# A change to a kernel

A Trainium2 kernel in raw Bass. Each change is traced through the code before it is run; then its result is given, and at the end why.

## The inputs

From the reference program:

~~~python
kernel_name = 'mk_lm_tower_d1_tok_ids768_r4_d7879d'
~~~

The reference program's inputs, by name, type and shape:

~~~text
x: int32 [8, 256]
L0_tok_emb_table: float32 [50257, 64]
L0_tok_spos0: float32 [3, 64]
L0_tok_spos1: float32 [3, 64]
L0_attn_gamma_in: float32 [192]
L0_attn_beta_in: float32 [192]
L0_attn_W_in: float32 [192, 768]
L0_attn_conv_w: float32 [384, 3]
L0_attn_conv_b: float32 [384]
L0_attn_x_proj_w: float32 [2, 384, 44]
L0_attn_dt_w: float32 [2, 12, 384]
L0_attn_dt_b: float32 [2, 384]
L0_attn_A_log: float32 [2, 384, 16]
L0_attn_D_skip: float32 [2, 384]
L0_attn_merge_w: float32 [2]
L0_attn_gamma_out: float32 [384]
L0_attn_beta_out: float32 [384]
L0_attn_W_out: float32 [384, 192]
L0_ffn_router_w: float32 [8, 192]
L0_ffn_probe_w: float32 [24, 192]
L0_ffn_router_emb: float32 [8, 24]
L0_ffn_fatigue: float32 [8]
L0_ffn_energy: float32 [8]
L0_ffn_w_fast1: float32 [8, 192, 768]
L0_ffn_w_slow1: float32 [8, 192, 768]
L0_ffn_h_fast1: float32 [8, 192, 768]
L0_ffn_m_gate1: float32 [8]
L0_ffn_b1: float32 [8, 768]
L0_ffn_w_fast2: float32 [8, 768, 192]
L0_ffn_w_slow2: float32 [8, 768, 192]
L0_ffn_h_fast2: float32 [8, 768, 192]
L0_ffn_m_gate2: float32 [8]
L0_ffn_b2: float32 [8, 192]
~~~

## The kernel

This version passes the check below. Parts that the changes do not touch are left out, as marked.

~~~python
import concourse.bass as bass
from concourse import mybir
from contextlib import ExitStack
FP32 = mybir.dt.float32
BF16 = mybir.dt.bfloat16
I32 = mybir.dt.int32
U32 = mybir.dt.uint32
ALU = mybir.AluOpType
ACT = mybir.ActivationFunctionType
AX = mybir.AxisListType
P = 128
BATCH, SEQ = 8, 256
TOK = BATCH * SEQ
TILES = TOK // P
SUB = 64
NPOS = 3
C = 192
KT, KC = 2, C // 2
DI = 384
DB = DI // P
NS = 16
RANK = 12
GT = 512
NG = TOK // GT
TG = GT // P
SG = GT // SEQ
PAIR = 2
UG = 2 * (NS // PAIR)
NU = NG * UG
IG = UG * DB
ITEMS = NG * IG
E, H = 8, 768
HB = H // P
HT = TILES // 2
STATES, C_BUFS = 4, 3
SP = 3
DR = 24
RC = E + DR + 1 + E
EPS = 1e-5
CH_CONV, CH_CB, CH_DTB, CH_ALOG, CH_D = 0, 3, 4, 6, 38
CH = 40
SHIFT = P.bit_length() - 1
TOP = 2
SLOTS = (TOP * TOK - E) // P + E
BATCHES = (0, 2, 8, 16, 24, 32, SLOTS)
HH = H // 2
GATE_W = 2 * TG * DI
class Steps:
    def __init__(self, eng, sem, base=0):
        self.eng, self.sem, self.base, self.n = eng, sem, base, 0
    def __call__(self, ins):
        ins.then_inc(self.sem, 1)
        self.n += 1
    def wait(self):
        self.eng.wait_ge(self.sem, self.base + self.n)
    def then(self, ins):
        self(ins)
        self.wait()
def build(nc, tok, emb, spos, pos, chan, w_in, gb_in, xproj, dt_w, gb_out, w_out, merge, w_route, emb_t,
          energy, fatigue, gates12, b1, b2, wf1, ws1, hf1, wf2, ws2, hf2, gates_dram, b_rows, x_rows, y_rows, out):
    ctx = ExitStack()
    with ctx:
        def sb(name, shape, dt=FP32):
            return ctx.enter_context(nc.sbuf_tensor(name, shape, dt))
        def sem(name):
            return ctx.enter_context(nc.semaphore(name))
# ... lines 67 to 88 left out
        before = sb("before", [P, P])
# ... lines 90 to 115 left out
        ARENA = 44032
        arena = sb("arena", [P, ARENA])
        used = [0]
        def cut(shape, dt=FP32, parts=P):
            n = 1
            for s in shape:
                n *= s
            words = n if dt != BF16 else n // 2
            assert used[0] + words <= ARENA, used[0]
            v = arena[0:parts, used[0]:used[0] + words]
            used[0] += words
            if dt != FP32:
                v = v.bitcast(dt)
            if len(shape) == 2:
                v = v.rearrange("p (a b) -> p a b", b=shape[1])
            if len(shape) == 3:
                v = v.rearrange("p (a b c) -> p a b c", b=shape[1], c=shape[2])
            if len(shape) == 4:
                v = v.rearrange("p (a b c d) -> p a b c d", b=shape[1], c=shape[2], d=shape[3])
            return v
        u_all = [cut([DB, GT]) for _ in range(NG)]
        y_all = [m.rearrange("p a b -> p (a b)").rearrange("p (t d) -> p t d", d=DI) for m in u_all]
        temps = used[0]
        dt_all = [[cut([DB, GT]) for _ in range(2)] for _ in range(NG)]
        bt = cut([TILES, 2 * NS])
        fronts = used[0]
        c_bc = [None] + [cut([PAIR, GT]) for _ in range(C_BUFS - 1)]
        decay = [[cut([PAIR, GT]) for _ in range(DB)] for _ in range(2)]
        state = [cut([PAIR, GT]) for _ in range(STATES)]
        xt = [cut([PAIR, TG, DI]) for _ in range(2)]
        dtu_t = [[ln_flat[:, TG * DI * d:TG * DI * (d + 1)].rearrange("p (t c) -> p t c", t=TG) for d in range(2)],
                 [cut([TG, DI]) for _ in range(2)]]
        dtu = cut([DB, GT])
        c_bc[0] = cut([PAIR, GT])
        scan_end = used[0]
        dtu_at = scan_end - PAIR * GT - DB * GT
        used[0] = temps
        conv = [cut([DB, GT]) for _ in range(2)]
        sz = [cut([TG, DI]) for _ in range(2)]
        gate_in = [cut([2, TG, DI]) for _ in range(2)]
        used[0] = fronts
        w_in_sb = cut([KT, 2 * DI], parts=KC)
        pos_sb = cut([2, C])
        spos_sb = cut([2, NPOS, SUB])
        w_probe = cut([C], parts=DR)
        w_x = cut([DB, P])
        dt_w_sb = cut([DI], parts=64)
        gb_out_sb = cut([2, DI])
        after_params = used[0]
        rows = cut([TILES, SUB])
# ... lines 166 to 172 left out
        used[0] = after_params
        lb = [cut([GT]) for _ in range(2)]
        sp_pos, sp_e, sp_w = zip(*[[cut([DB, GT]) for _ in range(3)] for _ in range(SP)])
        assert used[0] <= dtu_at, (used[0], dtu_at)
        used[0] -= 3 * DB * GT
        xn = [cut([TG, C]) for _ in range(2)]
        xn_t = [cut([KT, GT], parts=KC) for _ in range(2)]
        used[0] = 0
        slot_rows = cut([SLOTS, C])
        slot_flat = slot_rows.rearrange("p a b -> p (a b)")
        HOT_B, HOT_A = TOP * TILES * P // 2, TOP * TILES * SLOTS
        PART = TOP * TILES // 4
# ... lines 185 to 203 left out
        def y_back(g):
            return w2_flat[:, TG * TOP * C * g:TG * TOP * C * (g + 1)].rearrange("p (t c) -> p t c", t=TG)
        LATE = E // 2
        used[0] = w1_at + LATE * KT * H
        gate_even, gate_odd = (cut([2, TG, DI]) for _ in range(2))
        assert used[0] <= w2_at
        used[0] = temps
        gate_back = [cut([2, TG, DI]), gate_odd, gate_even, gate_odd]
        used[0] = w2_at + LATE * HB * C
        y_t = [cut([DB, GT]) for _ in range(2)]
        x_g = [cut([TG, C]) for _ in range(2)]
        assert used[0] <= w2_at + E * HB * C
        x_g_t = [ln_flat[0:KC, KT * GT * i:KT * GT * (i + 1)].rearrange("p (k t) -> p k t", k=KT) for i in range(2)]
        h_pos = [ln_flat[:, H * i:H * i + H] for i in range(2)]
        h_t = [ln_flat[:, H * (2 + i):H * (3 + i)].rearrange("p (a b) -> p a b", b=P) for i in range(2)]
# ... lines 219 to 224 left out
        where_f, slot_f, place_f = (cut([TOP, TILES]) for _ in range(3))
        where_i, slot_i, place_i = (cut([TOP, TILES], I32) for _ in range(3))
        past = cut([SLOTS, E], parts=1)
        past_n = cut([SLOTS], parts=1)
        slot_expert = cut([SLOTS], I32, parts=1)
        cnt_i, cnt_s = (cut([E], I32) for _ in range(2))
        n_slots, end_slot, base_row = (cut([E]) for _ in range(3))
        held = cut([SLOTS])
        empty = cut([SLOTS])
        empty_s = cut([SLOTS])
        src_2 = cut([SLOTS], I32)
        src_row = cut([SLOTS], I32)
        dst_row = cut([SLOTS], I32)
        ps = ctx.enter_context(nc.psum_tensor("ps", [P, 8, 512], FP32))
        Y, X_BANK, T_BANK = 0, 3, 7
        y_ps = ps[:, Y:Y + DB, :].rearrange("p a b -> p (a b)")
        s_tok = sem("tokens_loaded")
        s_front = sem("front_loaded")
        s_par = sem("params_loaded")
        s_rows = [sem("rows_gathered_0"), sem("rows_gathered_1")]
        s_ln_in = sem("layer_norm_variance_ready")
        s_rstd_in = sem("layer_norm_rstd_ready")
        s_ident = sem("ident_ready")
        s_setup_v = sem("setup_vector")
        v_step = sem("vector_step")
        a_step = sem("scalar_step")
        p_step = sem("pool_step")
        s_sel_d = sem("select_logits_ready")
        s_sel_e = sem("select_exp_ready")
        s_sel_w = sem("select_weights_ready")
        s_cp = sem("row_copied")
# ... lines 256 to 269 left out
        s_bt_ps = sem("b_transposed")
        s_bt = sem("b_t_ready")
        s_dtu = sem("dtu_product_ready")
        s_dtu_ps = sem("dtu_transposed")
        s_dtu_t = sem("dtu_t_ready")
        s_dt_ps = sem("dt_product")
        s_pos = sem("softplus_pos_ready")
# ... lines 277 to 282 left out
        s_gate_in = sem("gate_terms_ready")
        s_gate_st = [sem("gate_terms_stored_0"), sem("gate_terms_stored_1")]
        s_gate_ld = [sem(f"gate_terms_loaded_{i}") for i in range(4)]
        s_c_st = [sem("c_rows_stored_0"), sem("c_rows_stored_1")]
        s_c_ld = [sem(f"c_broadcast_loaded_{i}") for i in range(C_BUFS)]
        s_dt = sem("dt_ready")
        s_skip = sem("skip_diagonals_ready")
        s_w_out = sem("w_out_loaded")
        s_yv = sem("y_left_banks")
        s_added = sem("layer_output_added")
        s_ln2 = sem("expert_norm_variance_ready")
        s_rstd2 = sem("expert_norm_rstd_ready")
        s_rstd_y = sem("y_norm_rstd_ready")
        s_ln_y = sem("y_norm_variance_ready")
        s_xt_a = sem("x_t_scaled_by_scalar")
        s_x_ps = sem("x_in_banks")
        s_edge = sem("decay_edges_zeroed")
        s_decay = sem("decay_ready")
        s_scan = sem("scan_done")
        s_mul = sem("c_multiplied")
        s_sum = sem("y_summed")
        s_yn = sem("y_normed")
        s_yt_ps = sem("y_transposed")
        s_yt = sem("y_t_ready")
        s_o_ps = sem("out_product")
        s_xg = sem("x_g_ready")
        s_xg_ps = sem("x_g_transposed")
        s_xg_t = sem("x_g_t_ready")
        s_r_ps = sem("router_product")
        s_r = sem("router_sums_kept")
        s_nrm = sem("norms_summed")
# ... lines 314 to 323 left out
        s_w1 = sem("first_weights_ready")
        s_w2 = sem("second_weights_ready")
        s_scaled = sem("second_outputs_scaled")
        s_bias = sem("bias_row_loaded")
        s_xs = [sem("expert_inputs_stored_0"), sem("expert_inputs_stored_1")]
        s_hots = sem("hots_ready")
        s_cnt = sem("counts_product")
        s_place = sem("places_ready")
        s_held = sem("held_product")
        s_src = sem("source_rows_ready")
        s_dst = sem("slot_tables_ready")
        s_gather = sem("slot_gather_done")
        s_slot_in = sem("slots_gathered")
        s_one = sem("bias_ones_ready")
        s_xc = sem("slot_input_copied")
        s_xt_ps = sem("slot_input_transposed")
        s_xt = sem("slot_input_t_ready")
        s_h_ps = sem("hidden_product")
        s_hr = sem("hidden_relu")
        s_ht_ps = sem("hidden_transposed")
        s_h = sem("hidden_ready")
        s_o2 = sem("expert_product")
        s_y = sem("slot_output_ready")
        s_scatter = sem("slot_scatter_done")
        s_back = [sem(f"outputs_back_{i}") for i in range(4)]
        s_final = sem("group_final")
        s_esq = sem("embedding_squared")
        s_rset = sem("router_setup_product")
        s_wr = sem("router_weights_ready")
        s_store = sem("stored")
        s_passed = sem("waits_passed")
        FRONT_LOADS, PAR_LOADS = 2, 22
        DT_BANK = 2
        c_rows = b_rows
        def unit_of(u):
            g, r = divmod(u, UG)
            return g, r // 2, r % 2
        def alone(eng):
            eng.sem_inc(s_passed, 1)
        block = ctx.enter_context(nc.Block())
        @block.sync
        def _(sp):
            sp.dma_start(tok_sb[:], tok).then_inc(s_tok, 16)
            sp.dma_start(spos_sb.rearrange("p a b c -> p (a b c)"), spos.to_broadcast([P, 2 * NPOS * SUB])).then_inc(s_front, 16)
            sp.dma_start(pos_sb, pos).then_inc(s_front, 16)
            sp.wait_ge(s_setup_v, 1)
            loads = [(chan_sb[:], chan), (w_in_sb, w_in), (gb_in_sb[:], gb_in),
                     (dt_w_sb[0:RANK, :], dt_w[0]), (dt_w_sb[32:32 + RANK, :], dt_w[1]),
                     (merge_sb[:], merge.to_broadcast([P, 2])),
                     (gb_out_sb.rearrange("p a b -> p (a b)"), gb_out.to_broadcast([P, 2 * DI]))]
            for d in range(2):
                loads.append((row_scale[64 + NS * d:64 + NS * (d + 1), :], merge[:, d:d + 1].to_broadcast([NS, 1])))
                for at, first, n in ((32 * d, 0, RANK), (64 + NS * d, RANK, NS), (96 + NS * d, RANK + NS, NS)):
                    loads.append((w_x[:, :, at:at + n], xproj[:, d, :, first:first + n]))
            loads += [(w_route_sb[:, :, 0:E + DR], w_route), (emb_t_sb[:], emb_t[0:DR, 0:E]), (w_probe, emb_t[0:DR, E:E + C]),
                      (energy_sb[:], energy.to_broadcast([P, E])), (fatigue_sb[:], fatigue.to_broadcast([P, E])),
                      (mg_sb[:].rearrange("p a b -> p (a b)"), gates12.to_broadcast([P, 2 * E])),
                      (b2_sb[:], b2)]
            assert len(loads) == PAR_LOADS, len(loads)
# ... lines 383 to 387 left out
            for g in range(NG):
                sp.wait_ge(s_lb, g + 1)
                for d in range(2):
                    sp.dma_start(c_rows[d, NS * g:NS * (g + 1), :], lb[g % 2][96 + NS * d:96 + NS * (d + 1), :]).then_inc(s_c_st[g % 2], 16)
            def load_c(u):
                g, pair, d = unit_of(u)
                first = NS * g + PAIR * pair
                sp.dma_start(c_bc[u % C_BUFS].rearrange("p n t -> p (n t)"),
                             c_rows[d, first:first + PAIR, :].rearrange("(o n) t -> o (n t)", o=1).to_broadcast([P, PAIR * GT])).then_inc(s_c_ld[u % C_BUFS], 16)
            for i in range(2):
                sp.wait_ge(s_c_st[i], 32 * NG // 2)
# ... lines 399 to 408 left out
            def load_first(e):
                for k, src in enumerate((wf1, ws1, hf1)):
                    sp.dma_start(raw1[k], src[bass.ds(e, 1), :, :, :].rearrange("e p a b -> (e p) a b")).then_inc(s_raw1, 16)
            def load_second(e):
                for k, src in enumerate((wf2, ws2, hf2)):
                    sp.dma_start(raw2[k], src[bass.ds(e, 1), :, :, :].rearrange("e p a b -> (e p) a b")).then_inc(s_raw2, 16)
# ... lines 415 to 423 left out
            for g in range(NG):
                sp.dma_start(y_back(g), y_rows[TOP * GT * g:TOP * GT * (g + 1), :].rearrange("(t p k) c -> p t (k c)", p=P, k=TOP)).then_inc(s_back[g], 16)
            for g in range(NG):
                sp.wait_ge(s_final, g + 1)
                sp.dma_start(out[GT * g:GT * (g + 1), :].rearrange("(t p) c -> p t c", p=P), resid[:, TG * g:TG * (g + 1), :]).then_inc(s_store, 16)
            sp.wait_ge(s_store, 16 * NG)
        @block.gpsimd
        def _(pool):
# ... lines 432 to 484 left out
            def combine(e):
                for raw, w, parts, row, loaded, made in ((raw1, w1, KC, 0, s_raw1, s_w1), (raw2, w2, P, 1, s_raw2, s_w2)):
                    f, s, h = (m.rearrange("p a b -> p (a b)") for m in raw)
                    n = w.shape[2] * w.shape[3]
                    flat = w.rearrange("p e a b -> p (e a b)")[0:parts]
                    pool.wait_ge(loaded, 48 * (e + 1))
                    st.then(g_.tensor_tensor(s, s, mg_sb[0:parts, row, e:e + 1].to_broadcast([parts, n]), ALU.mult))
                    st.then(g_.tensor_tensor(s, s, f, ALU.add))
                    g_.tensor_tensor(flat[:, n * e:n * (e + 1)], s, h, ALU.add).then_inc(made, 1)
            def gather(first, end):
                for s in range(first, end):
                    g_.indirect_dma_start(out=slot_rows[:, s, :], out_offset=None, in_=x_rows,
                                          in_offset=bass.IndirectOffsetOnAxis(ap=src_row[:, s:s + 1].bitcast(U32), axis=0)).then_inc(s_gather, 16)
# ... lines 498 to 510 left out
            for s in range(SLOTS):
                pool.wait_ge(s_y, s + 2)
                g_.indirect_dma_start(out=y_rows, out_offset=bass.IndirectOffsetOnAxis(ap=dst_row[:, s:s + 1].bitcast(U32), axis=0),
                                      in_=slot_rows[:, s, :], in_offset=None).then_inc(s_scatter, 16)
            pool.wait_ge(s_scatter, 16 * SLOTS)
        @block.vector
        def _(dve):
# ... lines 518 to 525 left out
            def moments(src, t0, n, m, done):
                for t in range(n):
                    st(v.bn_stats(stats[:, t0 + t, :], src(t)))
                st.wait()
                for t in range(n):
                    last = v.bn_aggr(m[:, t0 + t, :], stats[:, t0 + t, :])
                last.then_inc(done, 1)
            def newton(t0, n, m, root):
                var, r, a, b = m[:, t0:t0 + n, 1], root[:, t0:t0 + n], nt1[:, t0:t0 + n], nt2[:, t0:t0 + n]
                st.then(v.tensor_tensor(a, r, r, ALU.mult))
                st.then(v.scalar_tensor_tensor(b, var, EPS, a, ALU.add, ALU.mult))
                st.then(v.tensor_scalar(a, b, -0.5, 1.5, ALU.mult, ALU.add))
                st.then(v.tensor_tensor(r, r, a, ALU.mult))
            def select(h):
                half = slice(HT * h, HT * (h + 1))
                dve.wait_ge(s_rows[h], 16 * HT)
                six = rows[:, half, 0:2 * NPOS].rearrange("p t (i k) -> p t i k", k=NPOS)
                st.then(v.tensor_reduce(sel_m[:, half], six, AX.X, ALU.max))
                v.tensor_tensor(sel_d[:, half], six, sel_m[:, half].unsqueeze(3).to_broadcast([P, HT, 2, NPOS]), ALU.subtract).then_inc(s_sel_d, 1)
                dve.wait_ge(s_sel_e, h + 1)
                st.then(v.tensor_reduce(sel_s[:, half], sel_e[:, half], AX.X, ALU.add))
                st.then(v.reciprocal(sel_r[:, half], sel_s[:, half]))
                v.tensor_tensor(sel_w[:, half], sel_e[:, half], sel_r[:, half].unsqueeze(3).to_broadcast([P, HT, 2, NPOS]), ALU.mult).then_inc(s_sel_w, 1)
                dve.wait_ge(s_sel_w, h + 1)
                dve.wait_ge(s_front, 16 * FRONT_LOADS)
            def mix_in(h, i):
                half = slice(HT * h, HT * (h + 1))
                dst = ln_in[:, half, SUB * (i + 1):SUB * (i + 2)]
                for k in range(NPOS):
                    o = dst if k == 0 else mix[0]
                    st.then(v.tensor_tensor(o, spos_sb[:, i:i + 1, k, :].to_broadcast([P, HT, SUB]),
                                            sel_w[:, half, i, k:k + 1].to_broadcast([P, HT, SUB]), ALU.mult))
                    if k:
                        st.then(v.tensor_tensor(dst, dst, mix[0], ALU.add))
            def embed(h):
                half = slice(HT * h, HT * (h + 1))
                dve.wait_ge(s_cp, h + 1)
                st.then(v.scalar_tensor_tensor(
                    resid[:, half, :].rearrange("p (b t) c -> p b (t c)", t=2), ln_in[:, half, :].rearrange("p (b t) c -> p b (t c)", t=2),
                    float(C) ** 0.5, pos_sb.rearrange("p t c -> p (t c)").unsqueeze(1).to_broadcast([P, BATCH // 2, 2 * C]),
                    ALU.mult, ALU.add))
                moments(lambda t: resid[:, HT * h + t, :], HT * h, HT, mv, s_ln)
            def norm_twice(h):
                half = slice(HT * h, HT * (h + 1))
                dve.wait_ge(s_rstd, h + 1)
                newton(HT * h, HT, mv, rs)
                st.then(v.tensor_tensor(nt1[:, half], rs[:, half], rs[:, half], ALU.mult))
                v.tensor_tensor(mv2[:, half, 1], mv[:, half, 1], nt1[:, half], ALU.mult).then_inc(s_ln_in, 1)
                for t in range(HT * h, HT * (h + 1)):
                    last = v.tensor_scalar(ln_in[:, t, :], resid[:, t, :], mv[:, t, 0:1], rs[:, t:t + 1], ALU.subtract, ALU.mult)
                last.then_inc(s_lnin, 1)
                dve.wait_ge(s_lnin, h + 1)
                dve.wait_ge(s_rstd_in, h + 1)
                newton(HT * h, HT, mv2, rs2)
            def norm_in(g):
                if g >= 2:
                    dve.wait_ge(s_xn_ps, g - 1)
                for t in range(TG):
                    i = g * TG + t
                    last = v.tensor_scalar(xn[g % 2][:, t, :], ln_in[:, i, :], rs2[:, i:i + 1], None, ALU.mult)
                last.then_inc(s_xn, 1)
# ... lines 587 to 637 left out
            def correction(n):
                w, e = sp_w[n % SP], sp_e[n % SP]
                dve.wait_ge(s_e, n + 1)
                st.then(v.tensor_scalar(w, e, 1.0, None, ALU.add))
                v.scalar_tensor_tensor(w, w, -1.0, e, ALU.add, ALU.subtract).then_inc(s_c, 1)
            def dt_sum(n):
                dt = dt_all[n // 2][n % 2]
                dve.wait_ge(s_l, n + 1)
                dve.wait_ge(s_rc, n + 1)
                v.tensor_tensor(dt, sp_pos[n % SP], dt, ALU.add).then_inc(s_dt, 1)
            def times_u(g, d):
                n = 2 * g + d
                if n:
                    dve.wait_ge(s_dtu_ps, TG * n)
                v.tensor_tensor(dtu, dt_all[g][d], u_all[g], ALU.mult).then_inc(s_dtu, 1)
            for n in range(2 * NG):
# ... lines 654 to 666 left out
            def scan(i):
                u, blk = divmod(i, DB)
                d = u % 2
                dve.wait_ge(s_decay, i + 1)
                dve.wait_ge(s_x_ps, i + 1)
                if i >= STATES:
                    dve.wait_ge(s_sum, i - STATES + 1)
                a = decay[d][blk].rearrange("p n t -> p (n t)")
                x = ps[:, X_BANK + PAIR * (i % 2):X_BANK + PAIR * (i % 2 + 1), :].rearrange("p n t -> p (n t)")
                o = state[i % STATES].rearrange("p n t -> p (n t)")
                if d:
                    a, x, o = a[:, ::-1], x[:, ::-1], o[:, ::-1]
                v.tensor_tensor_scan(o, a, x, 0.0, ALU.mult, ALU.add).then_inc(s_scan, 1)
            def keep_y(g):
                dve.wait_ge(s_sum, IG * (g + 1))
                v.tensor_copy(y_all[g].rearrange("p t c -> p (t c)"), y_ps).then_inc(s_yv, 1)
            def moments_y(g):
                dve.wait_ge(s_yv, g + 1)
                moments(lambda t: y_all[g][:, t, :], TG * g, TG, mv, s_ln_y)
            for g in range(NG):
                for r in range(UG):
                    if r == 4 and g + 1 < NG:
                        times_u(g + 1, 0)
                    if r == 9 and g + 1 < NG:
                        times_u(g + 1, 1)
                    for blk in range(DB):
                        scan(IG * g + DB * r + blk)
                        if g and r == 0 and blk == 1:
                            keep_y(g - 1)
                        if g and r == 0 and blk == 2:
                            moments_y(g - 1)
            alone(dve)
            def gate_y(g):
                dve.wait_ge(s_gate_ld[g], 16)
                for t in range(TG):
                    i = TG * g + t
                    st(v.scalar_tensor_tensor(y_all[g][:, t, :], y_all[g][:, t, :], mv[:, i, 0:1], gate_back[g][:, 0, t, :],
                                              ALU.subtract, ALU.mult))
                st.wait()
                for t in range(TG):
                    i = TG * g + t
                    last = v.scalar_tensor_tensor(y_all[g][:, t, :], y_all[g][:, t, :], rs[:, i:i + 1], gate_back[g][:, 1, t, :],
                                                  ALU.mult, ALU.add)
                last.then_inc(s_yn, 1)
            def add_layer(g):
                dve.wait_ge(s_o_ps, g + 1)
                part = resid[:, TG * g:TG * (g + 1), :]
                v.tensor_tensor(part.rearrange("p (a b) c -> p a (b c)", b=2), part.rearrange("p (a b) c -> p a (b c)", b=2),
                                ps[:, 3:5, 0:2 * C], ALU.add).then_inc(s_added, 1)
                dve.wait_ge(s_added, g + 1)
                moments(lambda t: resid[:, TG * g + t, :], TG * g, TG, mv2, s_ln2)
            def norm_x(g):
                dve.wait_ge(s_rstd2, g + 1)
                newton(TG * g, TG, mv2, rs2)
                if g >= 2:
                    dve.wait_ge(s_xg_ps, g - 1)
                    dve.wait_ge(s_xs[g % 2], 16)
                for t in range(TG):
                    i = TG * g + t
                    last = v.tensor_scalar(x_g[g % 2][:, t, :], resid[:, i, :], mv2[:, i, 0:1], rs2[:, i:i + 1], ALU.subtract, ALU.mult)
                last.then_inc(s_xg, 1)
# ... lines 728 to 747 left out
            dve.wait_ge(s_nrm_r, 3)
            st(v.tensor_scalar(rt_1["m"][:], rt_1["n"][:], 1e-12, None, ALU.max))
            st(v.tensor_scalar(gain_r[:], gain[:], 1e-12, None, ALU.max))
            st.wait()
# ... lines 752 to 757 left out
            def by_tile(m):
                return m[:].unsqueeze(2).to_broadcast([P, TILES, E])
            def by_expert(m):
                return m[:].unsqueeze(1).to_broadcast([P, TILES, E])
# ... lines 762 to 819 left out
            def each(m, n):
                return m.rearrange("p k t -> p (k t)").unsqueeze(2).to_broadcast([P, TOP * TILES, n])
# ... lines 822 to 833 left out
            st.then(v.tensor_scalar(empty, held, 0.0, None, ALU.is_equal))
            v.tensor_scalar(src_row, src_2, 1, None, ALU.logical_shift_right).then_inc(s_src, 1)
            st.then(v.tensor_tensor(empty_s, empty, spare[:], ALU.mult))
            v.scalar_tensor_tensor(dst_row, held, -1.0, empty_s, ALU.add, ALU.add).then_inc(s_dst, 1)
# ... lines 838 to 844 left out
            def relu(s, half):
                dve.wait_ge(s_h_ps, s + 1)
                dve.wait_ge(s_ht_ps, s + 1)
                v.tensor_scalar(h_pos[half].rearrange("p (a b) -> p a b", a=2), ps[:, 0:2, 0:HH], 0.0, None, ALU.max).then_inc(s_hr, 1)
            def keep(s):
                dve.wait_ge(s_o2, s + 2)
                row = slot_rows[:, bass.ds(s, 1), :].rearrange("p a c -> p (a c)") if not isinstance(s, int) else slot_rows[:, s, :]
                v.tensor_copy(row, ps[:, 3, 0:C]).then_inc(s_y, 1)
# ... lines 853 to 883 left out
        def _(act):
# ... lines 885 to 887 left out
            def rstd(t0, n, m, root, ready, k, done):
                act.wait_ge(ready, k)
                st.then(a.activation(nt2[:, t0:t0 + n], m[:, t0:t0 + n, 1], ACT.Ln, bias=eps_sb[:]))
                a.activation(root[:, t0:t0 + n], nt2[:, t0:t0 + n], ACT.Exp, scale=-0.5).then_inc(done, 1)
            act.wait_ge(s_setup_v, 1)
            def select_exp(h):
                half = slice(HT * h, HT * (h + 1))
                act.wait_ge(s_sel_d, h + 1)
                a.activation(sel_e[:, half], sel_d[:, half], ACT.Exp).then_inc(s_sel_e, 1)
                a.activation(ln_in[:, half, 0:SUB], rows[:, half], ACT.Copy).then_inc(s_cp, 1)
            def norm_roots(h):
                rstd(HT * h, HT, mv, rs, s_ln, h + 1, s_rstd)
                rstd(HT * h, HT, mv2, rs2, s_ln_in, h + 1, s_rstd_in)
            select_exp(0)
            norm_roots(0)
            act.wait_ge(s_par, 16 * (PAR_LOADS))
            a.activation(neg_a[:], chan_sb[:, :, CH_ALOG:CH_ALOG + 2 * NS].rearrange("p b (d n) -> p b d n", n=NS), ACT.Exp).then_inc(s_nega, 1)
            def keep_xn_t(g):
                act.wait_ge(s_xn_ps, g + 1)
                if g >= 2:
                    act.wait_ge(s_z, TG * (g - 1))
                for k in range(KT):
                    a.activation(xn_t[g % 2][:, k, :], ps[0:KC, k, :], ACT.Identity, scale=gb_in_sb[:, k, 0:1],
                                 bias=gb_in_sb[:, k, 1:2]).then_inc(s_xn_t, 1)
# ... lines 912 to 915 left out
            for g in range(NG):
# ... lines 917 to 920 left out
                for t in range(TG):
                    n = TG * g + t
                    act.wait_ge(s_z, n + 1)
                    a.activation(sz[g % 2][:, t, :], ps[:, 5 + n % 3, 0:DI], ACT.Silu).then_inc(s_sz, 1)
                for blk in range(DB):
                    act.wait_ge(s_conv, DB * g + blk + 1)
                    a.activation(u_all[g][:, blk, :], conv[g % 2][:, blk, :], ACT.Silu).then_inc(s_u, 1)
            def keep_lb(g):
                act.wait_ge(s_lb_ps, g + 1)
                if g >= 2:
                    act.wait_ge(s_c_st[g % 2], 32)
                a.activation(lb[g % 2], ps[:, 0, :], ACT.Copy, scale=row_scale[:]).then_inc(s_lb, 1)
            def keep_bt(g):
                act.wait_ge(s_bt_ps, g + 1)
                a.activation(bt[:, TG * g:TG * (g + 1), :], ps[:, 1, 0:TG * 2 * NS].rearrange("p (t n) -> p t n", t=TG), ACT.Copy).then_inc(s_bt, 1)
            a.preload_act_table_set("natural_log_exp_and_others")
            keep_lb(0)
            for g in range(NG):
                for d in range(2):
# ... lines 940 to 949 left out
                    dt = dt_all[g][d]
                    for blk in range(DB):
                        act.wait_ge(s_dt_ps, DB * n + blk + 1)
                        bias = chan_sb[:, blk, CH_DTB + d:CH_DTB + d + 1]
                        bank = ps[:, DT_BANK + DB * d + blk, :]
                        st(a.activation(dt[:, blk, :], bank, ACT.Abs, bias=bias))
                        a.activation(sp_pos[n % SP][:, blk, :], bank, ACT.Relu, bias=bias).then_inc(s_pos, 1)
                    st.wait()
                    a.activation(sp_e[n % SP], dt, ACT.Exp, scale=-1.0).then_inc(s_e, 1)
                    if d == 1 and g + 1 < NG:
                        keep_lb(g + 1)
                    act.wait_ge(s_e, n + 1)
                    a.activation(dt, sp_e[n % SP], ACT.Ln, bias=1.0).then_inc(s_l, 1)
                    if d == 0:
                        keep_bt(g)
            def keep_dtu_t(g, d, t):
                n = 8 * g + TG * d + t
                act.wait_ge(s_dtu_ps, n + 1)
                a.activation(dtu_t[g % 2][d][:, t, :], ps[:, T_BANK, 0:DI], ACT.Copy).then_inc(s_dtu_t, 1)
            def keep_first_dtu_t(d):
                act.wait_ge(s_dtu_ps, TG * (d + 1))
                for t in range(TG):
                    at = DT_BANK * GT + DB * GT * d + DI * t
                    a.activation(dtu_t[0][d][:, t, :], ps[:].rearrange("p a b -> p (a b)")[:, at:at + DI], ACT.Copy).then_inc(s_dtu_t, 1)
            def scale_x(u):
                g, pair, d = unit_of(u)
                act.wait_ge(s_dtu_t, 8 * g + TG * (d + 1))
                if u >= 2:
                    act.wait_ge(s_x_ps, DB * (u - 1))
                for k in range(PAIR * TG):
                    n, t = divmod(k, TG)
                    col = NS * d + PAIR * pair + n
                    last = a.activation(xt[u % 2][:, n, t, :], dtu_t[g % 2][d][:, t, :], ACT.Copy, scale=bt[:, TG * g + t, col:col + 1])
                last.then_inc(s_xt_a, 1)
            def exps(u):
                g, pair, d = unit_of(u)
                lo, hi = (1, SEQ) if d == 0 else (0, SEQ - 1)
                for blk in range(DB):
                    if u >= 2:
                        act.wait_ge(s_scan, DB * (u - 2) + blk + 1)
                    out_a = decay[d][blk].rearrange("p n (s t) -> p n s t", t=SEQ)
                    src = dt_all[g][d][:, blk, :].rearrange("p (s t) -> p s t", t=SEQ)
                    for n in range(PAIR):
                        last = a.activation(out_a[:, n, :, lo:hi], src[:, :, lo:hi], ACT.Exp,
                                            scale=neg_a[:, blk, d, PAIR * pair + n:PAIR * pair + n + 1])
                    last.then_inc(s_decay, 1)
            act.wait_ge(s_res, 2)
            act.wait_ge(s_xn, NG)
# ... lines 998 to 1001 left out
                act.wait_ge(s_c_st[i], 32 * NG // 2)
            for d in range(2):
                for blk in range(DB):
                    edge = decay[d][blk].rearrange("p n (s t) -> p n s t", t=SEQ)[:, :, :, 0 if d == 0 else SEQ - 1]
                    last = a.activation(edge, zeros[:], ACT.Copy)
            last.then_inc(s_edge, 1)
            act.wait_ge(s_bt, NG)
            scale_x(0)
            keep_first_dtu_t(1)
            act.wait_ge(s_edge, 1)
            for u in range(NU):
                g, r = divmod(u, UG)
                exps(u)
                if u + 1 < NU:
                    scale_x(u + 1)
                if g + 1 < NG and 6 <= r < 6 + 2 * TG:
                    keep_dtu_t(g + 1, *divmod(r - 6, TG))
                if u == UG * (NG - 1) + 4:
                    rstd(0, TG * (NG - 1), mv, rs, s_ln_y, NG - 1, s_rstd_y)
            def load_gate(g):
                act.dma_start(gate_back[g].rearrange("p a b c -> p (a b c)"), gates_dram[g]).then_inc(s_gate_ld[g], 16)
            act.wait_ge(s_sum, ITEMS)
            act.dma_start(w_out_sb, w_out).then_inc(s_w_out, 16)
            load_gate(1)
            load_gate(2)
            rstd(TG * (NG - 1), TG, mv, rs, s_ln_y, NG, s_rstd_y)
            def keep_y_t(g):
                act.wait_ge(s_yt_ps, g + 1)
                if g >= 2:
                    act.wait_ge(s_o_ps, g - 1)
                a.activation(y_t[g % 2], ps[:, 0:DB, :], ACT.Copy).then_inc(s_yt, 1)
                if g == 1:
                    act.wait_ge(s_yn, g + 1)
                    load_gate(g + 2)
            def route(g):
                act.wait_ge(s_xg, g + 1)
                act.dma_start(x_rows[GT * g:GT * (g + 1), :].rearrange("(t p) c -> p t c", p=P), x_g[g % 2]).then_inc(s_xs[g % 2], 16)
                act.wait_ge(s_xg_ps, g + 1)
                if g >= 2:
                    act.wait_ge(s_r_ps, g - 1)
                a.activation(x_g_t[g % 2], ps[0:KC, 5:5 + KT, :], ACT.Copy).then_inc(s_xg_t, 1)
            def keep_routed(g):
                act.wait_ge(s_r_ps, g + 1)
                a.activation(routed[:, TG * g:TG * (g + 1), :],
                             ps[:, 7, :].rearrange("p (t c) -> p t c", t=TG)[:, :, 0:RC], ACT.Copy).then_inc(s_r, 1)
            keep_y_t(0)
            for g in range(NG):
# ... lines 1049 to 1060 left out
            route(NG - 1)
            keep_routed(NG - 1)
            act.dma_start(w1[KC:KC + 1, :, 1, :], b1).then_inc(s_bias, 16)
            act.wait_ge(s_r, NG)
            a.activation(rt_sq, routed[:, :, E:E + DR], ACT.Square).then_inc(s_nrm, 1)
            act.wait_ge(s_nrm_r, 2)
            a.activation(rt_1["n"][:], rt_1["n2"][:], ACT.Sqrt).then_inc(s_nrm_r, 1)
            act.wait_ge(s_gd, 1)
            a.activation(rt_1["e"][:], rt_1["d"][:], ACT.Exp).then_inc(s_ge, 1)
            for part in range(4):
                act.wait_ge(s_gt_ps, part + 1)
                a.activation(gate_t[:, GT * part:GT * (part + 1)], ps[0:E, 3 + part, :], ACT.Copy).then_inc(s_gt, 1)
            def copy_x(s, half):
                act.wait_ge(s_slot_in, s + 1)
                if not isinstance(s, int) or s >= 2:
                    act.wait_ge(s_xt_ps, s - 1)
                a.activation(x_cur[half], slot_rows[:, bass.ds(s, 1), :].rearrange("p a c -> p (a c)"), ACT.Copy).then_inc(s_xc, 1)
            def keep_x_t(s, half):
                act.wait_ge(s_xt_ps, s + 1)
                if not isinstance(s, int) or s >= 2:
                    act.wait_ge(s_h_ps, s - 1)
                a.activation(slot_x_t[half][0:KC], ps[0:KC, 2, 0:KT * P].rearrange("p (k t) -> p k t", t=P), ACT.Copy).then_inc(s_xt, 1)
            def square(s, half):
                act.wait_ge(s_ht_ps, s + 3)
                if not isinstance(s, int) or s >= 2:
                    act.wait_ge(s_o2, s)
                a.activation(h_t[half].rearrange("p (a b) c -> p a (b c)", a=2), ps[:, 4:6, 0:HH], ACT.Square).then_inc(s_h, 1)
            copy_x(0, 0)
            copy_x(1, 1)
            keep_x_t(0, 0)
            copy_x(2, 0)
            keep_x_t(1, 1)
            square(0, 0)
            with act.Fori(0, (SLOTS - 3) // 2) as pair:
                for i in range(2):
                    s = 2 * pair + 1 + i
                    copy_x(s + 2, 1 - i)
                    keep_x_t(s + 1, i)
# ... lines 1099 to 1102 left out
            for g in range(1, NG):
                act.wait_ge(s_back[g], 16)
                for t in range(TG):
                    y = y_back(g)[:, t, C:2 * C]
                    last = a.activation(y, y, ACT.Copy, scale=rt_1["g1"][:, TG * g + t:TG * g + t + 1])
                last.then_inc(s_scaled, 1)
        @block.tensor
        def _(pe):
            t_ = nc.tensor
            mm = t_.matmul
            def transpose(o, src, parts, start=True, at=0):
                return mm(o, src, ident[at:at + parts, at:at + parts], start=start, stop=True, is_transpose=True, skip_group_check=True)
            pe.wait_ge(s_ident, 1)
            pe.wait_ge(s_par, 16 * (PAR_LOADS))
            def norm_transposes(g):
                pe.wait_ge(s_xn, g + 1)
                for t in range(TG):
                    for k in range(KT):
                        last = transpose(ps[0:KC, k, P * t:P * t + P], xn[g % 2][:, t, KC * k:KC * k + KC], P)
                last.then_inc(s_xn_ps, 1)
            norm_transposes(0)
            for g in range(NG):
# ... lines 1125 to 1134 left out
                for t in range(TG):
# ... lines 1136 to 1138 left out
                    for k in range(KT):
                        last = mm(ps[:, 5 + n % 3, 0:DI], x[:, k, P * t:P * t + P], w_in_sb[:, k, DI:2 * DI], start=k == 0, stop=k == KT - 1)
                    last.then_inc(s_z, 1)
            def projections(g):
                pe.wait_ge(s_u, DB * (g + 1))
                if g:
                    pe.wait_ge(s_lb, g)
                for blk in range(DB):
                    last = mm(ps[:, 0, :], w_x[:, blk, :], u_all[g][:, blk, :], start=blk == 0, stop=blk == DB - 1)
                last.then_inc(s_lb_ps, 1)
# ... lines 1149 to 1156 left out
            for g in range(NG):
# ... lines 1158 to 1164 left out
                if g:
                    pe.wait_ge(s_bt, g)
                else:
                    pe.wait_ge(s_wr, 1)
                for t in range(TG):
                    last = transpose(ps[:, 1, 2 * NS * t:2 * NS * (t + 1)], lb[g % 2][64:96, P * t:P * t + P], 2 * NS, at=64)
                last.then_inc(s_bt_ps, 1)
                if g + 1 < NG:
                    projections(g + 1)
            def dtu_transposes(g, d, t, at):
                for blk in range(DB):
                    c = at + P * blk
                    last = transpose(ps[:, c // GT, c % GT:c % GT + P], dtu[:, blk, P * t:P * t + P], P)
                last.then_inc(s_dtu_ps, 1)
            for d in range(2):
                pe.wait_ge(s_dtu, d + 1)
                pe.wait_ge(s_pos, DB * (2 * NG - 1 + d))
                for t in range(TG):
                    dtu_transposes(0, d, t, DT_BANK * GT + DB * GT * d + DI * t)
            def x_transposes_of(i):
                u, blk = divmod(i, DB)
                if blk == 0:
                    pe.wait_ge(s_xt_a, u + 1)
                if i >= 2:
                    pe.wait_ge(s_scan, i - 1)
                for n in range(PAIR):
                    for t in range(TG):
                        last = transpose(ps[:, X_BANK + PAIR * (i % 2) + n, P * t:P * t + P], xt[u % 2][:, n, t, P * blk:P * blk + P], P)
                last.then_inc(s_x_ps, 1)
            def add(i):
                g, k = divmod(i, IG)
                blk = i % DB
                pe.wait_ge(s_mul, i + 1)
                if g and k == 0:
                    pe.wait_ge(s_yv, g)
                for n in range(PAIR):
                    for t in range(TG):
                        c = t * DB + blk
                        first = k == 0 and n == 0 and (t == 0 or c // 4 != (c - DB) // 4)
                        last = transpose(y_ps[:, P * c:P * c + P], state[i % STATES][:, n, P * t:P * t + P], P, start=first)
                last.then_inc(s_sum, 1)
            def skip_term(g, t):
                for blk in range(DB):
                    c = t * DB + blk
                    mm(y_ps[:, P * c:P * c + P], u_all[g][:, blk, P * t:P * t + P], skip[:, blk, :], start=False, stop=True,
                       skip_group_check=True)
            pe.wait_ge(s_lb, NG)
            pe.wait_ge(s_bt, NG)
            pe.wait_ge(s_pos, 2 * NG * DB)
            pe.wait_ge(s_skip, 1)
            pe.wait_ge(s_dtu_t, 2 * TG)
            LAG = 3
            for i in range(ITEMS + LAG):
                if i < ITEMS:
                    x_transposes_of(i)
                if i >= LAG:
                    add(i - LAG)
                if i < ITEMS and i % DB == DB - 1:
                    g, r = divmod(i // DB, UG)
                    if 2 <= r < 2 + TG:
                        skip_term(g, r - 2)
                    if g + 1 < NG and 5 <= r < 5 + 2 * TG:
                        d, t = divmod(r - 5, TG)
                        pe.wait_ge(s_dtu, 2 * (g + 1) + d + 1)
                        pe.wait_ge(s_dtu_t, 8 * (g + 1) + r - 5)
                        dtu_transposes(g + 1, d, t, T_BANK * GT)
            pe.wait_ge(s_yv, NG)
            pe.wait_ge(s_w_out, 16)
            pe.wait_ge(s_wr, 1)
            def y_transposes(g):
                pe.wait_ge(s_yn, g + 1)
                if g:
                    pe.wait_ge(s_yt, g)
                for t in range(TG):
                    for blk in range(DB):
                        last = transpose(ps[:, blk, P * t:P * t + P], y_all[g][:, t, P * blk:P * blk + P], P)
                last.then_inc(s_yt_ps, 1)
            def out_product(g):
                pe.wait_ge(s_yt, g + 1)
                if g:
                    pe.wait_ge(s_added, g)
                for t in range(TG):
                    for blk in range(DB):
                        last = mm(ps[:, 3 + t // 2, C * (t % 2):C * (t % 2) + C], y_t[g % 2][:, blk, P * t:P * t + P], w_out_sb[:, blk, :],
                                  start=blk == 0, stop=blk == DB - 1)
                last.then_inc(s_o_ps, 1)
# ... lines 1251 to 1288 left out
                   skip_group_check=True)
            for i in range(TOP * TILES):
                if i % PART == 0:
                    pe.wait_ge(s_place, i // PART + 1)
                last = mm(ps[:, 2, 0:2 * SLOTS], hot_b[:, i, :], hot_a[:, i, :, :].rearrange("p h b -> p (h b)"), start=i == 0, stop=i == TOP * TILES - 1)
            last.then_inc(s_held, 1)
            pe.wait_ge(s_acc, 1)
            w1_flat = w1.rearrange("p e a b -> p (e a b)")
            w2_all = w2.rearrange("p e a b -> p (e a b)")
            def expert_of(s):
                return t_.value_load(slot_expert[0:1, bass.ds(s, 1)], min_val=0, max_val=E - 1)
            def x_transposes(s, half):
                pe.wait_ge(s_xc, s + 1)
                for k in range(KT):
                    last = transpose(ps[0:KC, 2, P * k:P * k + P], x_cur[half][:, KC * k:KC * k + KC], P)
                last.then_inc(s_xt_ps, 1)
            def first_product(s, half, e):
                pe.wait_ge(s_w1, e + 1)
                pe.wait_ge(s_xt, s + 1)
                if not isinstance(s, int) or s:
                    pe.wait_ge(s_hr, s)
                for h in range(2):
                    for k in range(KT):
                        last = mm(ps[:, h, 0:HH], slot_x_t[half][0:KC + k, k, :],
                                  w1_flat[0:KC + k, bass.ds(e * (KT * H) + (k * H + h * HH), HH)], start=k == 0, stop=k == KT - 1)
                last.then_inc(s_h_ps, 1)
            def second_product(s, half, e):
                pe.wait_ge(s_w2, e + 1)
                pe.wait_ge(s_h, s + 1)
                pe.wait_ge(s_y, s + 1)
                for j in range(HB):
                    last = mm(ps[:, 3, 0:C], h_t[half][:, j, :], w2_all[:, bass.ds(e * (HB * C) + j * C, C)], start=j == 0, stop=j == HB - 1)
                last.then_inc(s_o2, 1)
            def h_transposes(s, half):
                pe.wait_ge(s_hr, s + 1)
                if not isinstance(s, int) or s:
                    pe.wait_ge(s_h, s)
                for j in range(HB):
                    last = transpose(ps[:, 4 + j // 3, P * (j % 3):P * (j % 3) + P], h_pos[half][:, P * j:P * j + P], P)
                last.then_inc(s_ht_ps, 1)
# ... lines 1329 to 1337 left out
            def slot(s, half):
                first_product(s, half, expert_of(s))
                if not (isinstance(s, int) and s == SLOTS - 1):
                    x_transposes(s + 1, 1 - half)
                second_product(s - 1, 1 - half, expert_of(s - 1))
                h_transposes(s, half)
            with pe.Fori(0, (SLOTS - 3) // 2) as pair:
                for i in range(2):
                    slot(2 * pair + 1 + i, 1 - i)
            slot(SLOTS - 2, 1)
            slot(SLOTS - 1, 0)
            second_product(SLOTS - 1, 0, expert_of(SLOTS - 1))
def _positions():
    import numpy as np
    depth = C // 2
    depths = (np.arange(depth, dtype=np.float32) / np.float32(depth))[None, :]
    rates = (np.float32(1.0) / np.power(np.float32(10000.0), depths)).astype(np.float32)
    rad = np.arange(SEQ, dtype=np.float32)[:, None] * rates
    table = np.concatenate([np.sin(rad), np.cos(rad)], axis=-1).astype(np.float32)
    return np.ascontiguousarray(table.reshape(SEQ // P, P, C).transpose(1, 0, 2))
def kernel(**inputs):
    import numpy as np
# ... lines 1360 to 1362 left out
    def per_channel(m, blocks):
        return m.reshape((blocks, m.shape[0] // blocks) + m.shape[1:]).swapaxes(0, 1)
    def per_expert(m, blocks):
        return m.reshape(E, blocks, m.shape[1] // blocks, m.shape[2]).transpose(0, 2, 1, 3)
# ... lines 1367 to 1397 left out
    aps = {k: nc.dram_tensor(k, m.shape, mybir.dt.from_np(m.dtype), kind="ExternalInput").ap() for k, m in arrays.items()}
    out = nc.dram_tensor("out", (TOK, C), FP32, kind="ExternalOutput").ap()
    gates_dram = nc.dram_tensor("gates_dram", (NG, P, GATE_W), FP32, kind="Internal").ap()
    b_rows = nc.dram_tensor("b_rows", (2, NG * NS, GT), FP32, kind="Internal").ap()
    x_rows = nc.dram_tensor("x_rows", (TOK, C), FP32, kind="Internal").ap()
    y_rows = nc.dram_tensor("y_rows", (TOP * TOK + SLOTS * P, C), FP32, kind="Internal").ap()
# ... lines 1404 to 1407 left out
~~~

## The check

Each version is built for the chip and then run in the instruction-level simulator with its race detector on. The run must end, and the outputs must be finite and agree with the reference within bounds. A version can fail by a data race, a semaphore race, a deadlock, NaN or inf, wrong values, a read of memory that it has not written, or a refusal by the build. The simulator fills memory that was never written with NaN and refuses most reads of bytes that still belong to an earlier tile. The race detector takes semaphore waits and drains, with what follows from them, as order. Queue order serves between TensorE's matmuls and transposes, except in the row-tile case below; on another engine it does not order a compute instruction's write after an earlier compute instruction's read, whatever the distance. It also counts as data races, when nothing orders them, two engines on one PSUM bank and 32-partition quadrant, reads included; two matmuls from different row tiles of one tiling mode into one bank and quadrant; and two Pool instructions in which different Q7 cores both read or both write the same 16 partitions, the cores being counted from each operand's start partition. A wait on an engine's compute instruction covers its earlier compute instructions. Most reads of SBUF or PSUM bytes last written under another tensor's name are refused, padding included.

## Change 1, to the kernel above

~~~diff
--- before.py
+++ after.py
@@ -142,9 +142,15 @@
         c_bc = [None] + [cut([PAIR, GT]) for _ in range(C_BUFS - 1)]
         decay = [[cut([PAIR, GT]) for _ in range(DB)] for _ in range(2)]
         state = [cut([PAIR, GT]) for _ in range(STATES)]
-        xt = [cut([PAIR, TG, DI]) for _ in range(2)]
+        ODD = P + 1
+        xt_flat = [cut([PAIR * TG * DI + DB * (ODD - P)]) for _ in range(2)]
         dtu_t = [[ln_flat[:, TG * DI * d:TG * DI * (d + 1)].rearrange("p (t c) -> p t c", t=TG) for d in range(2)],
                  [cut([TG, DI]) for _ in range(2)]]
+        def xt(i, n, t, blk=None):
+            at, step = DI * (TG * n + t), ODD if (n, t) == (PAIR - 1, TG - 1) else P
+            if blk is not None:
+                return xt_flat[i][:, at + step * blk:at + step * blk + P]
+            return xt_flat[i][:, at:at + DB * step].rearrange("p (b c) -> p b c", b=DB)[:, :, 0:P]
         dtu = cut([DB, GT])
         c_bc[0] = cut([PAIR, GT])
         scan_end = used[0]
@@ -295,6 +301,7 @@
         s_rstd_y = sem("y_norm_rstd_ready")
         s_ln_y = sem("y_norm_variance_ready")
         s_xt_a = sem("x_t_scaled_by_scalar")
+        s_xt_v = sem("x_t_scaled_by_vector")
         s_x_ps = sem("x_in_banks")
         s_edge = sem("decay_edges_zeroed")
         s_decay = sem("decay_ready")
@@ -336,7 +343,7 @@
         s_slot_in = sem("slots_gathered")
         s_one = sem("bias_ones_ready")
         s_xc = sem("slot_input_copied")
-        s_xt_ps = sem("slot_input_transposed")
+        s_xt_vs = sem("slot_input_transposed")
         s_xt = sem("slot_input_t_ready")
         s_h_ps = sem("hidden_product")
         s_hr = sem("hidden_relu")
@@ -683,6 +690,22 @@
             def moments_y(g):
                 dve.wait_ge(s_yv, g + 1)
                 moments(lambda t: y_all[g][:, t, :], TG * g, TG, mv, s_ln_y)
+            def scale_rest(u):
+                g, pair, d = unit_of(u)
+                n = NS * d + PAIR * pair + PAIR - 1
+                dve.wait_ge(s_dtu_t, 8 * g + TG * (d + 1))
+                if u >= 2:
+                    dve.wait_ge(s_x_ps, DB * (u - 1))
+                v.tensor_scalar(xt(u % 2, PAIR - 1, TG - 1), dtu_t[g % 2][d][:, TG - 1, :].rearrange("p (b c) -> p b c", b=DB),
+                                bt[:, TG * g + TG - 1, n:n + 1], None, ALU.mult).then_inc(s_xt_v, 1)
+            def keep_dtu_t(g, d, t):
+                n = 8 * g + TG * d + t
+                dve.wait_ge(s_dtu_ps, n + 1)
+                v.tensor_copy(dtu_t[g % 2][d][:, t, :], ps[:, T_BANK, 0:DI]).then_inc(s_dtu_t, 1)
+            dve.wait_ge(s_dtu_t, 2 * TG)
+            dve.wait_ge(s_bt, NG)
+            scale_rest(0)
+            scale_rest(1)
             for g in range(NG):
                 for r in range(UG):
                     if r == 4 and g + 1 < NG:
@@ -691,6 +714,10 @@
                         times_u(g + 1, 1)
                     for blk in range(DB):
                         scan(IG * g + DB * r + blk)
+                        if blk == 1 and g + 1 < NG and 6 <= r < 6 + 2 * TG:
+                            keep_dtu_t(g + 1, *divmod(r - 6, TG))
+                        if blk == DB - 1 and UG * g + r + 2 < NU:
+                            scale_rest(UG * g + r + 2)
                         if g and r == 0 and blk == 1:
                             keep_y(g - 1)
                         if g and r == 0 and blk == 2:
@@ -962,10 +989,6 @@
                     a.activation(dt, sp_e[n % SP], ACT.Ln, bias=1.0).then_inc(s_l, 1)
                     if d == 0:
                         keep_bt(g)
-            def keep_dtu_t(g, d, t):
-                n = 8 * g + TG * d + t
-                act.wait_ge(s_dtu_ps, n + 1)
-                a.activation(dtu_t[g % 2][d][:, t, :], ps[:, T_BANK, 0:DI], ACT.Copy).then_inc(s_dtu_t, 1)
             def keep_first_dtu_t(d):
                 act.wait_ge(s_dtu_ps, TG * (d + 1))
                 for t in range(TG):
@@ -976,10 +999,10 @@
                 act.wait_ge(s_dtu_t, 8 * g + TG * (d + 1))
                 if u >= 2:
                     act.wait_ge(s_x_ps, DB * (u - 1))
-                for k in range(PAIR * TG):
+                for k in range(PAIR * TG - 1):
                     n, t = divmod(k, TG)
                     col = NS * d + PAIR * pair + n
-                    last = a.activation(xt[u % 2][:, n, t, :], dtu_t[g % 2][d][:, t, :], ACT.Copy, scale=bt[:, TG * g + t, col:col + 1])
+                    last = a.activation(xt(u % 2, n, t), dtu_t[g % 2][d][:, t, :].rearrange("p (b c) -> p b c", b=DB), ACT.Copy, scale=bt[:, TG * g + t, col:col + 1])
                 last.then_inc(s_xt_a, 1)
             def exps(u):
                 g, pair, d = unit_of(u)
@@ -1014,8 +1037,6 @@
                 exps(u)
                 if u + 1 < NU:
                     scale_x(u + 1)
-                if g + 1 < NG and 6 <= r < 6 + 2 * TG:
-                    keep_dtu_t(g + 1, *divmod(r - 6, TG))
                 if u == UG * (NG - 1) + 4:
                     rstd(0, TG * (NG - 1), mv, rs, s_ln_y, NG - 1, s_rstd_y)
             def load_gate(g):
@@ -1073,10 +1094,10 @@
             def copy_x(s, half):
                 act.wait_ge(s_slot_in, s + 1)
                 if not isinstance(s, int) or s >= 2:
-                    act.wait_ge(s_xt_ps, s - 1)
+                    act.wait_ge(s_xt_vs, s - 1)
                 a.activation(x_cur[half], slot_rows[:, bass.ds(s, 1), :].rearrange("p a c -> p (a c)"), ACT.Copy).then_inc(s_xc, 1)
             def keep_x_t(s, half):
-                act.wait_ge(s_xt_ps, s + 1)
+                act.wait_ge(s_xt_vs, s + 1)
                 if not isinstance(s, int) or s >= 2:
                     act.wait_ge(s_h_ps, s - 1)
                 a.activation(slot_x_t[half][0:KC], ps[0:KC, 2, 0:KT * P].rearrange("p (k t) -> p k t", t=P), ACT.Copy).then_inc(s_xt, 1)
@@ -1185,11 +1206,12 @@
                 u, blk = divmod(i, DB)
                 if blk == 0:
                     pe.wait_ge(s_xt_a, u + 1)
+                    pe.wait_ge(s_xt_v, u + 1)
                 if i >= 2:
                     pe.wait_ge(s_scan, i - 1)
                 for n in range(PAIR):
                     for t in range(TG):
-                        last = transpose(ps[:, X_BANK + PAIR * (i % 2) + n, P * t:P * t + P], xt[u % 2][:, n, t, P * blk:P * blk + P], P)
+                        last = transpose(ps[:, X_BANK + PAIR * (i % 2) + n, P * t:P * t + P], xt(u % 2, n, t, blk), P)
                 last.then_inc(s_x_ps, 1)
             def add(i):
                 g, k = divmod(i, IG)
@@ -1301,7 +1323,7 @@
                 pe.wait_ge(s_xc, s + 1)
                 for k in range(KT):
                     last = transpose(ps[0:KC, 2, P * k:P * k + P], x_cur[half][:, KC * k:KC * k + KC], P)
-                last.then_inc(s_xt_ps, 1)
+                last.then_inc(s_xt_vs, 1)
             def first_product(s, half, e):
                 pe.wait_ge(s_w1, e + 1)
                 pe.wait_ge(s_xt, s + 1)
~~~

### Trace

1. Hunks in order.
 - Arena: `xt` becomes two flat buffers of 3075 words plus an indexing function. The last slice (n=1, t=3) has block step 129.
 - New semaphore `s_xt_v`.
 - `s_xt_ps` renamed to `s_xt_vs` at its declaration.
 - DVE: `scale_rest` and `keep_dtu_t` are defined, with waits on `s_dtu_t` and `s_bt`, then `scale_rest(0)` and `scale_rest(1)`.
 - DVE scan loop: `keep_dtu_t` at blk 1 and `scale_rest(u+2)` at blk 2.
 - ACT: `keep_dtu_t` is removed, `scale_x` does 7 slices instead of 8, and the call in the unit loop is removed.
 - ACT `copy_x` and `keep_x_t`: renamed semaphore.
 - PE: an added wait on `s_xt_v`, a new operand form for the transposes, and the renamed increment.

2. Arena sum in words.
 - `u_all` ends at 6144, `dt_all` at 18432, `bt` at 18944 (`fronts`), the two later `c_bc` at 20992, `decay` at 27136 and `state` at 31232.
 - The `xt` pair ends at 31232 + 6150 = 37382, `dtu_t[1]` at 40454, `dtu` at 41990 and `c_bc[0]` at 43014.
 - The limit is 44032, so 1018 words (4072 bytes) remain.
 - `dtu_at` = 43014 - 1024 - 1536 = 40454. The `sp_*` buffers end at 22976 + 1024 + 13824 = 37824, so `assert used[0] <= dtu_at` holds.
 - The second flat buffer starts at 34307, an odd word but a multiple of 4 bytes. The Trainium skill asks only for element alignment.

3. Index check.
 - For (n, t) = (1, 3), `at` = 384*7 = 2688. The view 2688:3075 is 387 words, split 3 by 129 and cut to 128.
 - The PE form for blk 2 starts at 2688 + 258 = 2946 and ends at 3074, matching the view's third block.
 - For (0, 0) to (1, 2) the step is 128, and (1, 2) ends at 2688. ACT and DVE therefore write disjoint words, and the pad words at +128 are never read.
 - Every (n, t) has a writer: ACT runs k = 0..6 and DVE does k = 7.
 - The scalar column `NS * d + PAIR * pair + PAIR - 1` equals ACT's `col` at n = 1, and the row `TG * g + TG - 1` is t = 3. The values match the old ones.

4. Operand legality.
 - `tensor_scalar` reads fp32 SBUF with a [P,1] fp32 scalar and writes fp32 SBUF in a 3-D pattern.
 - `tensor_copy` reads one PSUM tensor and writes fp32 to SBUF.
 - All of these start at partition 0.

5. Does the DVE start before its inputs exist?
 - It waits `s_dtu_t` >= 8 and `s_bt` >= 4. The eight increments come from `keep_first_dtu_t(0)` and `(1)` on ACT. The first call lies in left-out lines, but it is implied by `scale_x(0)` waiting for 4 beforehand.
 - ACT reaches `keep_first_dtu_t(1)` needing `s_dtu_ps` >= 8, from PE after `s_dtu` >= 2. Those increments come from `times_u(0, ·)`, which the visible scan loop never calls, so they belong to the left-out DVE lines before it.
 - Nothing ACT needs up to there comes from a scan: `s_edge`, `s_c_st` and `s_bt` are all earlier work. No cycle appears at the start.

6. Overlay question: the DVE's first writes land on words 33920..34305 and 36995..37380. These overlap `sp_pos[2]` (33216..34751), `xn[1]` (33984..34751) and `sp_w[2]` (36288..37823). Could an old reader still be live?
 - The old kernel let ACT write the same range (to within 3 words) after the waits it had done before `scale_x(0)`.
 - `keep_first_dtu_t(1)` follows `scale_x(0)` on ACT, and `exps(0)` and `scale_x(1)` add no foreign wait for u < 2. The DVE's wait for `s_dtu_t` >= 8 therefore inherits every order ACT had, plus ACT's own earlier accesses.
 - The DVE's own old reads, such as `dt_sum(5)`, come back through the same ACT waits.

7. `s_dtu_t` now has two incrementing engines. Can different increments meet one wait?
 - The DVE waits for 8 itself before its first `keep_dtu_t`, so ACT supplies 1..8 and the DVE supplies 9 onward, one engine in sequence. Every later threshold has a single source.

8. Bank 7 handshake, g = 0, first trip.
 - PE at the end of r=5 waits `s_dtu` >= 3 (given by `times_u(1, 0)` at DVE r=4) and `s_dtu_t` >= 8, then transposes, making `s_dtu_ps` 9.
 - DVE at r=6, blk 1 waits for 9, copies, and makes `s_dtu_t` 9. PE at the end of r=6 waits for 9.
 - Middle: `times_u(1, 1)` at DVE r=9 waits `s_dtu_ps` >= 12. That comes from PE at r=8, which needed `s_dtu_t` >= 11, given at DVE r=8, blk 1. PE at r=9 needs `s_dtu` >= 4 and `s_dtu_t` >= 12, the latter given at DVE r=9, blk 1, after `times_u`.
 - Last: PE at r=12 writes index 7, and DVE at r=13 copies it, making 16.
 - Each read and write of bank 7 has a wait between. `x` uses banks 3 to 6 and `y` banks 0 to 2, so no other engine meets the DVE in bank 7.

9. Does moving the copy into the scan stream lock DVE against PE?
 - PE at the end of item 3r+2 waits for the DVE copy after `scan(3r+1)`. That scan needs `x_transposes_of(3r+1)`, issued earlier, and `s_sum` >= 3r-2, i.e. `add(3r-3)`, done in PE iteration 3r. Both precede PE's wait.
 - The DVE copy needs the dtu transposes from the end of the previous r. Progress holds at every r from 6 to 13.

10. `scale_rest(u+2)` after scan item 3u+2.
 - It waits `s_x_ps` >= 3(u+1), already needed by that scan, so PE has finished reading `xt` half u%2. The overwrite is ordered.
 - At r=14 it prepares u' = UG*(g+1) with threshold 8(g+1)+4, and at r=15 threshold 8(g+1)+8. Both were made by r=13, and the semaphore wait also covers the DVE's own read after write.
 - PE's `s_xt_v` >= u+1 needs scan item 3u-4, while PE stands at item 3u having done `add(3u-4)`'s predecessors. From PE that scan itself needs only `x_transposes_of(3u-4)` and `add(3u-8)`, both already done, so no lock.
 - At the end `UG * g + r + 2 < NU` stops at 63, giving 64 increments for 64 units.

11. Can `keep_dtu_t` on the DVE overwrite a `dtu_t` that ACT still reads?
 - At g=1, r=6 it writes `dtu_t[0]`, last read by `scale_x(15)` on ACT and `scale_rest(15)` on DVE.
 - The DVE has passed `s_decay` counts from `exps(16)` and beyond, which follow `scale_x(15)` on ACT. Its own read returns through `s_xt_v`, PE and `s_x_ps`.
 - In the other direction, `scale_x(16)` on ACT at r=15 waits `s_dtu_t` >= 12, now given by the DVE at r=9.

12. Rename and remaining hunks.
 - All printed uses of the slot semaphore changed: two waits in `copy_x` and `keep_x_t`, and the increment in `x_transposes`, with values as before. No printed line still names `s_xt_ps` or indexes `xt[...]`.
 - After the scan, `load_gate` and `w_out_sb` start behind `s_sum` >= ITEMS, which follows every PE read of `xt` and, through `s_xt_v`, every DVE read of `dtu_t`.
 - Overlays defined in left-out lines are not judged. The shift there is at most 6 words.

13. Weighing. No fault was reached. The riskiest new access is the DVE's first write into `xt`, over the softplus buffers. It is closed by `dve.wait_ge(s_dtu_t, 2 * TG)`, which takes over ACT's ordering. Next is the bank 7 exchange, closed by `pe.wait_ge(s_dtu_t, 8 * (g + 1) + r - 5)`. The forecast is that the version passes. What doubt remains lies in omitted lines that could use an old name.

Verdict before the run: it passes the check (chance of passing: 89 in 100).

### Result

The version passed the check.

## Why change 1 passed

A near version failed with a data race:

~~~text
PsumBankConflict: PSUM bank conflict (core 0): DVE READ(ps) and the earlier PE WRITE(ps) both use PSUM bank 7, partitions 0-31, and nothing orders them: the earlier instruction is PE instruction #446 and engine DVE is only synchronized with PE instructions through #432.
Prior Instruction I-5149 :  PE Matmult out=[dt.float32@ps_set+3840:[[4096, 128], [1, 128]]] in=[dt.float32@ident_set:[[128, 128], [1, 128]], dt.float32@arena_set+41472:[[44032, 128], [1, 128]]] start_tensor_calc=True stop_tensor_calc=True is_transpose=True tile_size=(128, 128) tile_position=(0, 0)  update:S[dtu_transposed]++1
[cut]
~~~

From that version to this one (the hunks that bear on the fault; 3 others are left out):

~~~diff
--- before.py
+++ after.py
@@ -238,5 +244,4 @@
         ps = ctx.enter_context(nc.psum_tensor("ps", [P, 8, 512], FP32))
         Y, X_BANK, T_BANK = 0, 3, 7
-        zero_ps = ps[:, T_BANK, DI:GT]
         y_ps = ps[:, Y:Y + DB, :].rearrange("p a b -> p (a b)")
         s_tok = sem("tokens_loaded")
@@ -692,7 +697,6 @@
                 if u >= 2:
                     dve.wait_ge(s_x_ps, DB * (u - 1))
-                v.scalar_tensor_tensor(xt[u % 2][:, PAIR - 1, TG - 1, :].rearrange("p (b c) -> p b c", b=DB),
-                                       dtu_t[g % 2][d][:, TG - 1, :].rearrange("p (b c) -> p b c", b=DB), bt[:, TG * g + TG - 1, n:n + 1],
-                                       zero_ps.unsqueeze(1).to_broadcast([P, DB, P]), ALU.mult, ALU.add).then_inc(s_xt_v, 1)
+                v.tensor_scalar(xt(u % 2, PAIR - 1, TG - 1), dtu_t[g % 2][d][:, TG - 1, :].rearrange("p (b c) -> p b c", b=DB),
+                                bt[:, TG * g + TG - 1, n:n + 1], None, ALU.mult).then_inc(s_xt_v, 1)
             def keep_dtu_t(g, d, t):
                 n = 8 * g + TG * d + t
@@ -701,5 +705,4 @@
             dve.wait_ge(s_dtu_t, 2 * TG)
             dve.wait_ge(s_bt, NG)
-            st.then(v.memset(zero_ps, 0.0))
             scale_rest(0)
             scale_rest(1)
~~~

The easiest place to break was PSUM bank 7 (`T_BANK`). During the scan, PE writes it in `dtu_transposes(g + 1, d, t, T_BANK * GT)`, and the DVE now empties it.

In this version the DVE's only printed scan-loop read there is `keep_dtu_t`, behind `dve.wait_ge(s_dtu_ps, n + 1)`. PE's next write waits on `pe.wait_ge(s_dtu_t, 8 * (g + 1) + r - 5)`. `scale_rest` uses `v.tensor_scalar` on SBUF operands only.

The near version's `scale_rest` also read `zero_ps = ps[:, T_BANK, DI:GT]`, words 384 to 511 of bank 7, with no wait on `s_dtu_ps`. The message names a DVE read of `ps` against a PE write at 3840 = 7*512 + 256, block 2 of a transpose that increments `dtu_transposed`. The source, `arena` + 41472, is `dtu` (40448 without this version's six extra words) + 1024: block 2, t = 0.

The pair is likely `scale_rest(7)` after scan 17 against PE's first such transposes at r = 5. `keep_dtu_t` waits for them only at r = 6, and the DVE was synchronized only through #432, not #446.

The columns are disjoint. The deciding rule, from the check and the message and matched by the Trainium skill, goes by bank and 32-partition quadrant, reads included. Dropping `zero_ps` removes that read; the strided `xt` layout does not touch PSUM.

The trace in hindsight. The forecast was right. Step 8 decided it, tracing `s_dtu_ps` 9 to 16 and `s_dtu_t` 8 to 16 around bank 7; step 4 had already placed `scale_rest`'s operands in SBUF. One figure is short: step 6 says ACT's old range matches to within 3 words, but the DVE's second write ends at word 37380, five past the old 37375. Both ends lie inside `sp_w[2]`, so the argument stands. 

Two omissions change nothing. Step 8 skips `keep_first_dtu_t(1)`, whose reads reach word 4095 and so bank 7; the wait for `s_dtu_t` >= 8 orders them. Step 6 skips `xn[0]` (33216 to 33983), which also overlaps the first DVE write and is covered by the same wait.

Steps 5 and 12 leaned on left-out lines: the first `times_u` and `keep_first_dtu_t(0)` calls, and possible old names. The pass settles these for the simulator; no chip run is shown.

To carry over. When a PSUM evacuation moves to another engine, list every operand that engine reads or writes in that bank, disjoint columns and constant operands included, and find the wait that orders each against PE's writes to the same bank and quadrant.
